# A change to a kernel

A Trainium2 kernel in Tile for eight cores. Each change is traced through the code before it is run; then its result is given, and at the end why.

## The inputs

From the reference program:

~~~python
kernel_name = 'mk_xattn_seq_d1_seqx_r8_237627'
_drawn_inputs = setup_float32
def setup_float32(seed: int=0):
    np.random.seed(seed)
    _w = jnp.asarray
    def _rec_inputs():
        import jax
        import jax.numpy as jnp
        _rk = jax.random.key(0)
        x = -0.0002928 + 1 * jax.random.normal(jax.random.fold_in(_rk, 1), (64, 64, 256), jnp.float32)
        _lenS = 64 - jax.random.randint(jax.random.fold_in(_rk, 7), (64,), 0, max(1, 64 // 4) + 1, jnp.int32)
        _lenS2 = 64 - jax.random.randint(jax.random.fold_in(_rk, 8), (64,), 0, max(1, 64 // 4) + 1, jnp.int32)
        _ctx_2048P = jax.random.normal(jax.random.fold_in(_rk, 11), (64, 16, 256), jnp.float32)
        _ctx_2048c = jax.random.dirichlet(jax.random.fold_in(_rk, 511), 0.3 * jnp.ones((16,), jnp.float32), (64, 64))
        _ctx_2048t = jnp.einsum('bsk,bkd->bsd', _ctx_2048c, _ctx_2048P)
        _ctx_2048t = _ctx_2048t * jax.lax.rsqrt(jnp.mean(jnp.square(_ctx_2048t)) + 1e-12) * 0.953939
        ctx_2048 = -1.39393e-06 + 0.999914 * (_ctx_2048t + 0.3 * jax.random.normal(jax.random.fold_in(_rk, 611), (64, 64, 256), jnp.float32))
        return (x, ctx_2048)
    x, ctx_2048 = _rec_inputs()
    def _L0_xattn_setup():
        import jax, jax.numpy as jnp
        import numpy as np
        N, C, S, S2, H, CTX = (4, 64, 256, 256, 8, 64)
        EPS = 1e-05
        key = jax.random.key(0)
        ks = jax.random.split(key, 6)
        sd = lambda fan: 1.0 / np.sqrt(fan)
        return {'input': jax.random.normal(ks[0], (N, C, S), jnp.float32), 'context': jax.random.normal(ks[1], (N, CTX, S2), jnp.float32), 'gamma': jnp.ones((C,), jnp.float32), 'beta': jnp.zeros((C,), jnp.float32), 'Wq': jax.random.normal(ks[2], (C * H, C), jnp.float32) * sd(C), 'bq': jnp.zeros((C * H,), jnp.float32), 'Wkv': jax.random.normal(ks[3], (C * H * 2, CTX), jnp.float32) * sd(CTX), 'bkv': jnp.zeros((C * H * 2,), jnp.float32), 'Wo': jax.random.normal(ks[4], (C, C * H), jnp.float32) * sd(C * H), 'bo': jnp.zeros((C,), jnp.float32)}
    _L0_xattn_all = _L0_xattn_setup()
    _L0_xattn_in = {k: v for k, v in _L0_xattn_all.items() if k in ('gamma', 'beta', 'Wq', 'bq', 'Wkv', 'bkv', 'Wo', 'bo')}
    del _L0_xattn_all
    return {'x': x, 'ctx_2048': ctx_2048, 'L0_xattn_gamma': _L0_xattn_in['gamma'], 'L0_xattn_beta': _L0_xattn_in['beta'], 'L0_xattn_Wq': _L0_xattn_in['Wq'], 'L0_xattn_bq': _L0_xattn_in['bq'], 'L0_xattn_Wkv': _L0_xattn_in['Wkv'], 'L0_xattn_bkv': _L0_xattn_in['bkv'], 'L0_xattn_Wo': _L0_xattn_in['Wo'], 'L0_xattn_bo': _L0_xattn_in['bo']}
def setup_float32(seed=0):
    import zlib
    import numpy as np
    out = dict(_drawn_inputs(seed))
    spreads = {'L0_xattn_gamma': (1.0, 0.2),
     'L0_xattn_beta': (0.0, 0.1),
     'L0_xattn_bq': (0.0, 0.1),
     'L0_xattn_bkv': (0.0, 0.1),
     'L0_xattn_bo': (0.0, 0.1)}
    factors = {}
    for name, (base, spread) in spreads.items():
        noise = np.random.default_rng([zlib.crc32(name.encode()), seed]).standard_normal(out[name].shape)
        drawn = base * np.exp(spread * noise) if base else spread * noise
        out[name] = jnp.asarray(drawn.astype(out[name].dtype))
    for name, factor in factors.items():
        out[name] = (out[name] * factor).astype(out[name].dtype)
    return out
def setup_inputs():
    return {k: jnp.asarray(v).astype(jnp.bfloat16) for k, v in setup_float32(0).items()}
~~~

## The kernel

This version passes the check below.

~~~python
from contextlib import ExitStack
from concourse import bass, mybir
BF16 = mybir.dt.bfloat16
F32 = mybir.dt.float32
ALU = mybir.AluOpType
ACTF = mybir.ActivationFunctionType
ENG = mybir.EngineType
CORES = ("core_a", "core_b", "hbm")
def input_shard_spec():
    return {"x": (CORES, None, None), "ctx_2048": (CORES, None, None)}
def col2(v):
    a = v[:]
    return bass.AP(tensor=a.tensor, offset=a.offset, ap=[[0, 2], [1, 64], [1, 1]])
def kernel(tc, ins, outs):
    nc = tc.nc
    x, ctx = ins["x"], ins["ctx_2048"]
    gamma, beta = ins["L0_xattn_gamma"], ins["L0_xattn_beta"]
    wq, bq = ins["L0_xattn_Wq"], ins["L0_xattn_bq"]
    wkv, bkv = ins["L0_xattn_Wkv"], ins["L0_xattn_bkv"]
    wo, bo = ins["L0_xattn_Wo"], ins["L0_xattn_bo"]
    out = outs[0]
    with ExitStack() as es:
        const = es.enter_context(tc.sbuf_pool(name="const", bufs=1))
        work = es.enter_context(tc.sbuf_pool(name="work", bufs=3))
        ps_s = es.enter_context(tc.psum_pool(name="ps_s", bufs=2))
        ps_z = es.enter_context(tc.psum_pool(name="ps_z", bufs=1))
        ps_t = es.enter_context(tc.psum_pool(name="ps_t", bufs=1))
        ps_g = es.enter_context(tc.psum_pool(name="ps_g", bufs=1))
        es.enter_context(tc.manual_schedule(engines={ENG.PE, ENG.DVE, ENG.Activation, ENG.SP, ENG.Pool}))
        x_sb = const.tile([128, 4, 256], BF16, name="x_sb")
        nc.sync.dma_start(out=x_sb[:, 0, :], in_=x[0:2].rearrange("t c s -> (t c) s"))
        nc.sync.dma_start(out=x_sb[:, 1:4, :], in_=x[2:8].rearrange("(j t) c s -> (t c) j s", t=2))
        wq_sb = const.tile([128, 4, 64], BF16, name="wq_sb")
        nc.sync.dma_start(out=wq_sb[:], in_=wq[:, :].rearrange("(h p) c -> p h c", p=128))
        wk_sb = const.tile([128, 4, 64], BF16, name="wk_sb")
        nc.sync.dma_start(out=wk_sb[:], in_=wkv[0:512, :].rearrange("(h p) c -> p h c", p=128))
        gb_sb = const.tile([128, 2], BF16, name="gb_sb")
        nc.sync.dma_start(out=gb_sb[:, 0:1], in_=col2(gamma))
        ctxd = const.tile([128, 8, 256], BF16, name="ctxd")
        for dup in range(2):
            nc.sync.dma_start(out=ctxd[64 * dup : 64 * dup + 64, 0:2], in_=ctx[0:2].rearrange("b d s -> d b s"))
        for dup in range(2):
            nc.sync.dma_start(out=ctxd[64 * dup : 64 * dup + 64, 2:8], in_=ctx[2:8].rearrange("b d s -> d b s"))
        wv_sb = const.tile([128, 4, 64], BF16, name="wv_sb")
        nc.sync.dma_start(out=wv_sb[:], in_=wkv[512:1024, :].rearrange("(h p) c -> p h c", p=128))
        wo_sb = const.tile([64, 512], BF16, name="wo_sb")
        nc.sync.dma_start(out=wo_sb[:], in_=wo[:, :])
        bq_sb = const.tile([128, 4], BF16, name="bq_sb")
        beta_sb = const.tile([128, 64], BF16, name="beta_sb")
        nc.gpsimd.dma_start(out=beta_sb[:], in_=bass.AP(tensor=beta[:].tensor, offset=beta[:].offset, ap=[[0, 128], [1, 64]]))
        nc.gpsimd.dma_start(out=bq_sb[:], in_=bq[:].rearrange("(h p) -> p h", p=128))
        bv_sb = const.tile([128, 4], BF16, name="bv_sb")
        nc.sync.dma_start(out=bv_sb[:], in_=bkv[512:1024].rearrange("(h p) -> p h", p=128))
        nc.sync.dma_start(out=gb_sb[:, 1:2], in_=col2(bo))
        one = const.tile([128, 2], F32, name="one")
        nc.vector.memset(one[:, 0:1], 1.0)
        nc.vector.memset(one[:, 1:2], 1e-5)
        junk = const.tile([128, 256], BF16, name="junk")
        nc.scalar.activation(out=junk[:, 0:1], in_=one[:, 0:1], func=ACTF.Sqrt)
        warm = const.tile([128, 512], BF16, name="warm")
        nc.vector.memset(warm[:], 1.0)
        blk = const.tile([128, 3, 128], F32, name="blk")
        a_sb = [const.tile([128, 2, 2, 128], BF16, name=f"a_sb{hq}") for hq in range(2)]
        nc.vector.memset(blk[:], 0.0)
        nc.vector.memset(blk[0:64, 0, :], 1.0 / 16384)
        nc.vector.memset(blk[64:128, 1, :], 1.0 / 16384)
        nc.vector.memset(blk[0:64, 2, 0:64], 1.0 / 16384)
        nc.vector.memset(blk[64:128, 2, 64:128], 1.0 / 16384)
        nc.vector.memset(a_sb[0][:], 0.0)
        nc.vector.memset(a_sb[1][:], 0.0)
        ident = const.tile([128, 128], BF16, name="ident")
        nc.gpsimd.memset(ident[:], 1.0)
        nc.gpsimd.affine_select(
            out=ident[:], in_=ident[:], pattern=[[-1, 128]], compare_op=ALU.is_equal,
            fill=0.0, base=0, channel_multiplier=1,
        )
        ctxT = const.tile([128, 8, 2, 65], BF16, name="ctxT")
        nc.gpsimd.memset(ctxT[:, :, :, 64:65], 1.0)
        w_ps = ps_s.tile([128, 2, 512], F32, name="s_ps")
        for _ in range(7):
            nc.tensor.matmul(w_ps[:, 0, :], lhsT=warm[:, 0:128], rhs=warm[:], start=True, stop=True)
        st = const.tile([128, 4, 2], F32, name="st")
        for j in range(4):
            nc.scalar.activation(out=junk[:], in_=x_sb[:, j, :], func=ACTF.Square, accum_out=st[:, j, 1:2])
            nc.vector.tensor_reduce(out=st[:, j, 0:1], in_=x_sb[:, j, :], op=ALU.add, axis=mybir.AxisListType.X)
        gbf = const.tile([128, 2], F32, name="gbf")
        nc.vector.tensor_copy(out=gbf[:, 0:1], in_=gb_sb[:, 0:1])
        qb_t = const.tile([128, 4, 64], F32, name="qb_t")
        nc.gpsimd.tensor_tensor(out=qb_t[:], in0=wq_sb[:], in1=beta_sb[:].unsqueeze(1).to_broadcast([128, 4, 64]), op=ALU.mult)
        for w in (32, 16, 8, 4, 2, 1):
            nc.gpsimd.tensor_tensor(out=qb_t[:, :, 0:w], in0=qb_t[:, :, 0:w], in1=qb_t[:, :, w : 2 * w], op=ALU.add)
        qb_b = const.tile([128, 4], BF16, name="qb_b")
        nc.gpsimd.tensor_tensor(out=qb_b[:], in0=qb_t[:, :, 0], in1=bq_sb[:], op=ALU.add)
        a_ps = ps_s.tile([128, 2, 512], F32, name="s_ps")
        small = ps_t.tile([128, 32], F32, name="t_ps")
        def fold(hp):
            for par in range(2):
                r = slice(64 * par, 64 * par + 64)
                for t in range(2):
                    nc.tensor.matmul(
                        a_ps[64 * t : 64 * t + 64, par, 64 * hp : 64 * hp + 64],
                        lhsT=wq_sb[r, hp, :], rhs=wk_sb[r, hp, :], start=True, stop=True,
                    )
        def fold_out(hq, t, eng):
            r = slice(64 * t, 64 * t + 64)
            dst = a_sb[hq][r, t].rearrange("p h (a d) -> p a h d", a=2)
            src = a_ps[r, :, 128 * hq : 128 * hq + 128].rearrange("p a (h d) -> p a h d", h=2)
            if eng is nc.scalar:
                nc.scalar.activation(out=dst, in_=src, func=ACTF.Identity, scale=gbf[r, 0:1])
            else:
                nc.vector.tensor_scalar(out=dst, in0=src, scalar1=gbf[r, 0:1], scalar2=None, op0=ALU.mult)
        fold(0)
        fold(1)
        nc.tensor.matmul(small[:, 0:2], lhsT=blk[:, 0, :], rhs=st[:, 0, :], start=True, stop=True)
        nc.tensor.matmul(small[:, 2:4], lhsT=blk[:, 1, :], rhs=st[:, 0, :], start=True, stop=True)
        nc.tensor.matmul(small[:, 4:10], lhsT=blk[:, 2, :], rhs=st[:, 1:4, :].rearrange("p a b -> p (a b)"), start=True, stop=True)
        fold(2)
        fold(3)
        fold_out(0, 0, nc.scalar)
        nv = const.tile([128, 5], F32, name="nv")
        rs = const.tile([128, 5], F32, name="rs")
        nm = const.tile([128, 5], F32, name="nm")
        for i in range(5):
            nc.vector.tensor_scalar(
                out=nv[:, i : i + 1], in0=small[:, 2 * i : 2 * i + 1], scalar1=small[:, 2 * i : 2 * i + 1],
                scalar2=small[:, 2 * i + 1 : 2 * i + 2], op0=ALU.mult, op1=ALU.subtract,
            )
        nc.vector.tensor_scalar(out=nv[:], in0=nv[:], scalar1=0.0, scalar2=None, op0=ALU.min)
        nc.scalar.activation(out=rs[:], in_=nv[:], func=ACTF.Sqrt, scale=-1.0, bias=one[:, 1:2])
        nc.scalar.activation(out=junk[:, 0:1], in_=one[:, 0:1], func=ACTF.Exp)
        fold_out(1, 0, nc.vector)
        for hp in range(2):
            nc.tensor.matmul(small[:, 16 + hp : 17 + hp], lhsT=a_sb[0][:, 0, hp, :], rhs=warm[:, 0:1], start=True, stop=True)
        for hp in range(4):
            for par in range(2):
                r = slice(64 * par, 64 * par + 64)
                nc.tensor.matmul(small[r, 12 + hp : 13 + hp], lhsT=wk_sb[r, hp, :], rhs=qb_b[r, hp : hp + 1], start=True, stop=True)
        gs = [[const.tile([128, 2, 2, 256], BF16, name=f"g{j}_{hq}") for hq in range(2)] for j in range(4)]
        nb = const.tile([128, 2, 4], F32, name="nb")
        us = const.tile([128, 8], F32, name="us")
        def first(g_ps, t, hq):
            for hi in range(2):
                nc.tensor.matmul(g_ps[:, 256 * hi : 256 * hi + 256], lhsT=a_sb[hq][:, t, hi, :], rhs=x_sb[:, 0, :], start=True, stop=True)
        def first_out(g_ps, t, hq):
            for hi in range(2):
                hp = 2 * hq + hi
                nc.vector.tensor_scalar(
                    out=gs[0][hq][:, t, hi, :], in0=g_ps[:, 256 * hi : 256 * hi + 256],
                    scalar1=rs[:, t : t + 1], scalar2=nb[:, t, hp : hp + 1], op0=ALU.mult, op1=ALU.add,
                )
        g0 = ps_g.tile([128, 512], F32, name="g_ps")
        first(g0, 0, 0)
        for hp in range(2):
            nc.tensor.matmul(small[:, 18 + hp : 19 + hp], lhsT=a_sb[1][:, 0, hp, :], rhs=warm[:, 0:1], start=True, stop=True)
        g1 = ps_z.tile([128, 2, 512], F32, name="z_ps")
        first(g1[:, 0, :], 0, 1)
        nc.vector.reciprocal(out=rs[:], in_=rs[:])
        nc.vector.tensor_copy(out=us[:], in_=small[:, 12:20])
        mu = small[:, 0:10].rearrange("p (i k) -> p i k", k=2)[:, :, 0]
        nc.vector.scalar_tensor_tensor(out=nm[:], in0=mu, scalar=-1.0, in1=rs[:], op0=ALU.mult, op1=ALU.mult)
        for t in range(2):
            nc.vector.scalar_tensor_tensor(
                out=nb[:, t, :], in0=us[:, 4:8], scalar=nm[:, t : t + 1], in1=us[:, 0:4], op0=ALU.mult, op1=ALU.add,
            )
        first_out(g0, 0, 0)
        xn = const.tile([128, 4, 256], BF16, name="xn")
        for j in range(1, 4):
            nc.gpsimd.tensor_scalar(
                out=xn[:, j, :], in0=x_sb[:, j, :], scalar1=rs[:, j + 1 : j + 2], scalar2=nm[:, j + 1 : j + 2],
                op0=ALU.mult, op1=ALU.add,
            )
        woT = const.tile([128, 4, 64], BF16, name="woT")
        bt_sb = const.tile([128, 4, 64], BF16, name="bt_sb")
        ob = const.tile([128, 1], F32, name="ob")
        def context(b0, b1):
            c_ps = ps_t.tile([128, 8, 64], BF16, name="t_ps")
            for i in range(2 * (b1 - b0)):
                b, kt = b0 + i // 2, i % 2
                nc.tensor.transpose(c_ps[:, i, :], ctxd[0:64, b, 128 * kt : 128 * kt + 128], ident[0:64, 0:64])
            nc.vector.tensor_copy(
                out=ctxT[:, b0:b1, :, 0:64], in_=c_ps[:, 0 : 2 * (b1 - b0), :].rearrange("p (b k) d -> p b k d", k=2),
            )
        def out_weights():
            w_ps = ps_t.tile([128, 4, 64], BF16, name="t_ps")
            for hp in range(4):
                nc.tensor.transpose(w_ps[:, hp, :], wo_sb[:, 128 * hp : 128 * hp + 128], ident[0:64, 0:64])
            nc.vector.tensor_copy(out=woT[:], in_=w_ps[:])
        def out_fold():
            b_ps = ps_g.tile([128, 4, 64], F32, name="g_ps")
            for hp in range(4):
                for par in range(2):
                    r = slice(64 * par, 64 * par + 64)
                    nc.tensor.matmul(b_ps[r, hp, :], lhsT=wv_sb[r, hp, :], rhs=woT[r, hp, :], start=True, stop=True)
            nc.vector.tensor_copy(out=bt_sb[:], in_=b_ps[:])
            o_ps = ps_t.tile([128, 1], F32, name="t_ps")
            for hp in range(4):
                for t in range(2):
                    nc.tensor.matmul(o_ps[64 * t : 64 * t + 64, :], lhsT=woT[:, hp, :], rhs=bv_sb[:, hp : hp + 1], start=hp == 0, stop=hp == 3)
            nc.vector.tensor_copy(out=gbf[:, 1:2], in_=gb_sb[:, 1:2])
            nc.vector.tensor_tensor(out=ob[:], in0=o_ps[:], in1=gbf[:, 1:2], op=ALU.add)
        res = [const.tile([128, 256], BF16, name=f"res{j}") for j in range(4)]
        every = [const.tile([128, 8, 256], BF16, name=f"every{j}") for j in range(4)]
        zt = [const.tile([128, 4, 256], BF16, name=f"zt{b}") for b in range(8)]
        p_t, z_t, zn_t = {}, {}, {}
        def scores(n):
            u, kt = n // 2, n % 2
            b, hq = u // 2, u % 2
            s_ps = ps_s.tile([128, 2, 512], F32, name="s_ps")
            for par in range(2):
                r = slice(64 * par, 64 * par + 64)
                nc.tensor.matmul(
                    s_ps[:, par, :], lhsT=ctxd[r, b, 128 * kt : 128 * kt + 128],
                    rhs=gs[b // 2][hq][r, b % 2].rearrange("p h q -> p (h q)"), start=True, stop=True,
                )
            p = p_t[n] = work.tile([128, 2, 2, 256], BF16, name="p", bufs=5)
            nc.scalar.activation(
                out=p[:].rearrange("p a h q -> p (a h q)"), in_=s_ps[:].rearrange("p a c -> p (a c)"), func=ACTF.Exp, scale=0.125,
            )
        def values(u):
            b = u // 2
            z = ps_z.tile([128, 2, 512], F32, name="z_ps")
            for qt in range(2):
                for hi in range(2):
                    for par in range(2):
                        for kt in range(2):
                            c = 65 * (2 * hi + par)
                            nc.tensor.matmul(
                                z[:, qt, c : c + 65], lhsT=p_t[2 * u + kt][:, par, hi, 128 * qt : 128 * qt + 128],
                                rhs=ctxT[:, b, kt, :], start=kt == 0, stop=kt == 1,
                            )
            zv = z[:, :, 0:260].rearrange("p t (h d) -> p t h d", d=65)
            rc = work.tile([128, 2, 4], F32, name="rc")
            nc.vector.reciprocal(out=rc[:], in_=zv[:, :, :, 64])
            zn = zn_t[u] = work.tile([128, 2, 4, 64], BF16, name="zn")
            nc.vector.tensor_tensor(out=zn[:], in0=zv[:, :, :, 0:64], in1=rc[:].unsqueeze(3).to_broadcast([128, 2, 4, 64]), op=ALU.mult)
        def turn(u):
            b, hq = u // 2, u % 2
            t_ps = ps_t.tile([128, 2, 256], BF16, name="t_ps")
            for qt in range(2):
                for hi in range(2):
                    nc.tensor.transpose(
                        t_ps[:, hi, 128 * qt : 128 * qt + 128],
                        zn_t[u][:, qt, 2 * hi : 2 * hi + 2, :].rearrange("p a d -> p (a d)"), ident[:],
                    )
            nc.vector.tensor_copy(out=zt[b][:, 2 * hq : 2 * hq + 2, :], in_=t_ps[:])
        def project(j, hp):
            g_ps = ps_g.tile([128, 2, 256], F32, name="g_ps")
            for t in range(2):
                nc.tensor.matmul(g_ps[:, t, :], lhsT=a_sb[hp // 2][:, t, hp % 2, :], rhs=xn[:, j, :], start=True, stop=True)
            nc.vector.tensor_scalar(out=gs[j][hp // 2][:, :, hp % 2, :], in0=g_ps[:], scalar1=us[:, hp : hp + 1], scalar2=None, op0=ALU.add)
        o_v = out[:, :, :].rearrange("(r j t) c s -> j t c r s", r=8, t=2)
        def finish(j, ts=(0, 1)):
            f_ps = ps_g.tile([128, 256], F32, name="g_ps")
            for hp in range(4):
                for t in ts:
                    nc.tensor.matmul(f_ps[64 * t : 64 * t + 64, :], lhsT=bt_sb[:, hp, :], rhs=zt[2 * j + t][:, hp, :], start=hp == 0, stop=hp == 3)
            r = slice(64 * ts[0], 64 * ts[-1] + 64)
            nc.vector.scalar_tensor_tensor(out=res[j][r], in0=f_ps[r], scalar=ob[r], in1=x_sb[r, j, :], op0=ALU.add, op1=ALU.add)
        def send(j):
            inc = cc.remote_dma_broadcast_einops(every[j][:], res[j][:], remote_sem=cc.sems[j], repeat="R p f -> S p R f")
            cc.wait_inc(cc.sems[j], inc, acquire=[every[j][:]])
            nc.sync.dma_start(out=o_v[j, 0], in_=every[j][0:64])
            nc.sync.dma_start(out=o_v[j, 1], in_=every[j][64:128])
        with tc.collective(replica_groups=[list(range(8))], shared_outs=[e[:] for e in every], sems=4) as cc:
            scores(0)
            scores(1)
            fold_out(0, 1, nc.vector)
            first_out(g1[:, 0, :], 0, 1)
            fold_out(1, 1, nc.vector)
            scores(2)
            context(0, 2)
            first(g1[:, 1, :], 1, 0)
            first_out(g1[:, 1, :], 1, 0)
            g2 = ps_g.tile([128, 512], F32, name="g_ps")
            first(g2, 1, 1)
            first_out(g2, 1, 1)
            project(1, 0)
            for u in range(16):
                if 2 * u + 3 < 32:
                    scores(2 * u + 3)
                values(u)
                if u >= 1:
                    turn(u - 1)
                if u == 1:
                    context(2, 6)
                if u == 2:
                    context(6, 8)
                if u == 3:
                    out_weights()
                if u == 4:
                    out_fold()
                if u < 11:
                    project((u + 1) // 4 + 1, (u + 1) % 4)
                if u in (7, 11, 14):
                    j = (7, 11, 14).index(u)
                    finish(j)
                    send(j)
                if 2 * u + 4 < 32:
                    scores(2 * u + 4)
            turn(15)
            finish(3)
            send(3)
~~~

## The check

Each version is built for the chip and then run in the instruction-level simulator with its race detector on. The run must end, and the outputs must be finite and agree with the reference within bounds. A version can fail by a data race, a semaphore race, a deadlock, NaN or inf, wrong values, a read of memory that it has not written, or a refusal by the build. The simulator fills memory that was never written with NaN and refuses most reads of bytes that still belong to an earlier tile. Tile gives a tile its slot at its first write; tiles of one tag take their slots in the order in which the code first writes them, while other ready work may be reordered; a deadlock over slots is found when the kernel is built.

## Change 1, to the kernel above

~~~diff
--- before.py
+++ after.py
@@ -24,8 +24,7 @@
         work = es.enter_context(tc.sbuf_pool(name="work", bufs=3))
         ps_s = es.enter_context(tc.psum_pool(name="ps_s", bufs=2))
         ps_z = es.enter_context(tc.psum_pool(name="ps_z", bufs=1))
-        ps_t = es.enter_context(tc.psum_pool(name="ps_t", bufs=1))
-        ps_g = es.enter_context(tc.psum_pool(name="ps_g", bufs=1))
+        ps_b = es.enter_context(tc.psum_pool(name="ps_b", bufs=1))
         es.enter_context(tc.manual_schedule(engines={ENG.PE, ENG.DVE, ENG.Activation, ENG.SP, ENG.Pool}))
         x_sb = const.tile([128, 4, 256], BF16, name="x_sb")
         nc.sync.dma_start(out=x_sb[:, 0, :], in_=x[0:2].rearrange("t c s -> (t c) s"))
@@ -60,14 +59,14 @@
         warm = const.tile([128, 512], BF16, name="warm")
         nc.vector.memset(warm[:], 1.0)
         blk = const.tile([128, 3, 128], F32, name="blk")
-        a_sb = [const.tile([128, 2, 2, 128], BF16, name=f"a_sb{hq}") for hq in range(2)]
         nc.vector.memset(blk[:], 0.0)
         nc.vector.memset(blk[0:64, 0, :], 1.0 / 16384)
         nc.vector.memset(blk[64:128, 1, :], 1.0 / 16384)
         nc.vector.memset(blk[0:64, 2, 0:64], 1.0 / 16384)
         nc.vector.memset(blk[64:128, 2, 64:128], 1.0 / 16384)
-        nc.vector.memset(a_sb[0][:], 0.0)
-        nc.vector.memset(a_sb[1][:], 0.0)
+        a_sb = [const.tile([128, 2, 2, 128], BF16, name=f"a_sb{hq}") for hq in range(2)]
+        nc.gpsimd.memset(a_sb[0][:], 0.0)
+        nc.gpsimd.memset(a_sb[1][:], 0.0)
         ident = const.tile([128, 128], BF16, name="ident")
         nc.gpsimd.memset(ident[:], 1.0)
         nc.gpsimd.affine_select(
@@ -77,22 +76,30 @@
         ctxT = const.tile([128, 8, 2, 65], BF16, name="ctxT")
         nc.gpsimd.memset(ctxT[:, :, :, 64:65], 1.0)
         w_ps = ps_s.tile([128, 2, 512], F32, name="s_ps")
-        for _ in range(7):
-            nc.tensor.matmul(w_ps[:, 0, :], lhsT=warm[:, 0:128], rhs=warm[:], start=True, stop=True)
+        small = w_ps[:, 1, 0:32]
+        a_ps = ps_z.tile([128, 2, 512], F32, name="z_ps")
+        bank = [ps_b.tile([128, 512], F32, name=f"bank{i}") for i in range(2)]
+        def spin(n):
+            for _ in range(n):
+                nc.tensor.matmul(w_ps[:, 0, :], lhsT=warm[:, 0:128], rhs=warm[:], start=True, stop=True)
         st = const.tile([128, 4, 2], F32, name="st")
-        for j in range(4):
+        sm = const.tile([128, 5, 2], F32, name="sm")
+        m2 = const.tile([128, 5], F32, name="m2")
+        nv = const.tile([128, 5], F32, name="nv")
+        rs = const.tile([128, 5], F32, name="rs")
+        nm = const.tile([128, 5], F32, name="nm")
+        gbf = const.tile([128, 2], F32, name="gbf")
+        qb_t = const.tile([128, 4, 64], F32, name="qb_t")
+        qb_f = const.tile([128, 4], F32, name="qb_f")
+        qb_b = const.tile([128, 4], BF16, name="qb_b")
+        gs = [[const.tile([128, 2, 2, 256], BF16, name=f"g{j}_{hq}") for hq in range(2)] for j in range(4)]
+        nb = const.tile([128, 2, 4], F32, name="nb")
+        us = const.tile([128, 8], F32, name="us")
+        xn = const.tile([128, 4, 256], BF16, name="xn")
+        def square(j):
             nc.scalar.activation(out=junk[:], in_=x_sb[:, j, :], func=ACTF.Square, accum_out=st[:, j, 1:2])
+        def total(j):
             nc.vector.tensor_reduce(out=st[:, j, 0:1], in_=x_sb[:, j, :], op=ALU.add, axis=mybir.AxisListType.X)
-        gbf = const.tile([128, 2], F32, name="gbf")
-        nc.vector.tensor_copy(out=gbf[:, 0:1], in_=gb_sb[:, 0:1])
-        qb_t = const.tile([128, 4, 64], F32, name="qb_t")
-        nc.gpsimd.tensor_tensor(out=qb_t[:], in0=wq_sb[:], in1=beta_sb[:].unsqueeze(1).to_broadcast([128, 4, 64]), op=ALU.mult)
-        for w in (32, 16, 8, 4, 2, 1):
-            nc.gpsimd.tensor_tensor(out=qb_t[:, :, 0:w], in0=qb_t[:, :, 0:w], in1=qb_t[:, :, w : 2 * w], op=ALU.add)
-        qb_b = const.tile([128, 4], BF16, name="qb_b")
-        nc.gpsimd.tensor_tensor(out=qb_b[:], in0=qb_t[:, :, 0], in1=bq_sb[:], op=ALU.add)
-        a_ps = ps_s.tile([128, 2, 512], F32, name="s_ps")
-        small = ps_t.tile([128, 32], F32, name="t_ps")
         def fold(hp):
             for par in range(2):
                 r = slice(64 * par, 64 * par + 64)
@@ -109,95 +116,123 @@
                 nc.scalar.activation(out=dst, in_=src, func=ACTF.Identity, scale=gbf[r, 0:1])
             else:
                 nc.vector.tensor_scalar(out=dst, in0=src, scalar1=gbf[r, 0:1], scalar2=None, op0=ALU.mult)
+        def colsum(hq):
+            for hi in range(2):
+                c = 16 + 2 * hq + hi
+                nc.tensor.matmul(small[:, c : c + 1], lhsT=a_sb[hq][:, 0, hi, :], rhs=warm[:, 0:1], start=True, stop=True)
+        def first(t, hq, bk):
+            for hi in range(2):
+                nc.tensor.matmul(bank[bk][:, 256 * hi : 256 * hi + 256], lhsT=a_sb[hq][:, t, hi, :], rhs=x_sb[:, 0, :], start=True, stop=True)
+        def first_out(t, hq, bk):
+            nc.vector.scalar_tensor_tensor(
+                out=gs[0][hq][:, t], in0=bank[bk][:].rearrange("p (h q) -> p h q", h=2), scalar=rs[:, t : t + 1],
+                in1=nb[:, t, 2 * hq : 2 * hq + 2].unsqueeze(2).to_broadcast([128, 2, 256]), op0=ALU.mult, op1=ALU.add,
+            )
+        spin(4)
+        square(0)
+        total(0)
+        nc.gpsimd.tensor_tensor(out=qb_t[:], in0=wq_sb[:], in1=beta_sb[:].unsqueeze(1).to_broadcast([128, 4, 64]), op=ALU.mult)
+        total(1)
+        for j in range(1, 4):
+            square(j)
+        for t in range(2):
+            nc.tensor.matmul(small[:, 2 * t : 2 * t + 2], lhsT=blk[:, t, :], rhs=st[:, 0, :], start=True, stop=True)
+        spin(1)
+        nc.vector.tensor_copy(out=sm[:, 0:2, :], in_=small[:, 0:4].rearrange("p (i k) -> p i k", k=2))
+        total(2)
+        nc.vector.tensor_tensor(out=m2[:, 0:2], in0=sm[:, 0:2, 0], in1=sm[:, 0:2, 0], op=ALU.mult)
+        nc.vector.tensor_copy(out=gbf[:, 0:1], in_=gb_sb[:, 0:1])
+        nc.vector.tensor_tensor(out=nv[:, 0:2], in0=m2[:, 0:2], in1=sm[:, 0:2, 1], op=ALU.subtract)
+        nc.vector.tensor_reduce(out=qb_f[:], in_=qb_t[:], op=ALU.add, axis=mybir.AxisListType.X)
+        nc.vector.tensor_scalar(out=nv[:, 0:2], in0=nv[:, 0:2], scalar1=0.0, scalar2=None, op0=ALU.min)
+        nc.scalar.activation(out=rs[:, 0:2], in_=nv[:, 0:2], func=ACTF.Sqrt, scale=-1.0, bias=one[:, 1:2])
+        nc.scalar.activation(out=junk[:, 0:1], in_=one[:, 0:1], func=ACTF.Exp)
         fold(0)
         fold(1)
-        nc.tensor.matmul(small[:, 0:2], lhsT=blk[:, 0, :], rhs=st[:, 0, :], start=True, stop=True)
-        nc.tensor.matmul(small[:, 2:4], lhsT=blk[:, 1, :], rhs=st[:, 0, :], start=True, stop=True)
-        nc.tensor.matmul(small[:, 4:10], lhsT=blk[:, 2, :], rhs=st[:, 1:4, :].rearrange("p a b -> p (a b)"), start=True, stop=True)
-        fold(2)
-        fold(3)
-        fold_out(0, 0, nc.scalar)
-        nv = const.tile([128, 5], F32, name="nv")
-        rs = const.tile([128, 5], F32, name="rs")
-        nm = const.tile([128, 5], F32, name="nm")
-        for i in range(5):
-            nc.vector.tensor_scalar(
-                out=nv[:, i : i + 1], in0=small[:, 2 * i : 2 * i + 1], scalar1=small[:, 2 * i : 2 * i + 1],
-                scalar2=small[:, 2 * i + 1 : 2 * i + 2], op0=ALU.mult, op1=ALU.subtract,
-            )
-        nc.vector.tensor_scalar(out=nv[:], in0=nv[:], scalar1=0.0, scalar2=None, op0=ALU.min)
-        nc.scalar.activation(out=rs[:], in_=nv[:], func=ACTF.Sqrt, scale=-1.0, bias=one[:, 1:2])
-        nc.scalar.activation(out=junk[:, 0:1], in_=one[:, 0:1], func=ACTF.Exp)
-        fold_out(1, 0, nc.vector)
-        for hp in range(2):
-            nc.tensor.matmul(small[:, 16 + hp : 17 + hp], lhsT=a_sb[0][:, 0, hp, :], rhs=warm[:, 0:1], start=True, stop=True)
+        nc.vector.tensor_tensor(out=qb_b[:], in0=qb_f[:], in1=bq_sb[:], op=ALU.add)
+        fold_out(0, 0, nc.vector)
         for hp in range(4):
             for par in range(2):
                 r = slice(64 * par, 64 * par + 64)
                 nc.tensor.matmul(small[r, 12 + hp : 13 + hp], lhsT=wk_sb[r, hp, :], rhs=qb_b[r, hp : hp + 1], start=True, stop=True)
-        gs = [[const.tile([128, 2, 2, 256], BF16, name=f"g{j}_{hq}") for hq in range(2)] for j in range(4)]
-        nb = const.tile([128, 2, 4], F32, name="nb")
-        us = const.tile([128, 8], F32, name="us")
-        def first(g_ps, t, hq):
-            for hi in range(2):
-                nc.tensor.matmul(g_ps[:, 256 * hi : 256 * hi + 256], lhsT=a_sb[hq][:, t, hi, :], rhs=x_sb[:, 0, :], start=True, stop=True)
-        def first_out(g_ps, t, hq):
-            for hi in range(2):
-                hp = 2 * hq + hi
-                nc.vector.tensor_scalar(
-                    out=gs[0][hq][:, t, hi, :], in0=g_ps[:, 256 * hi : 256 * hi + 256],
-                    scalar1=rs[:, t : t + 1], scalar2=nb[:, t, hp : hp + 1], op0=ALU.mult, op1=ALU.add,
-                )
-        g0 = ps_g.tile([128, 512], F32, name="g_ps")
-        first(g0, 0, 0)
-        for hp in range(2):
-            nc.tensor.matmul(small[:, 18 + hp : 19 + hp], lhsT=a_sb[1][:, 0, hp, :], rhs=warm[:, 0:1], start=True, stop=True)
-        g1 = ps_z.tile([128, 2, 512], F32, name="z_ps")
-        first(g1[:, 0, :], 0, 1)
-        nc.vector.reciprocal(out=rs[:], in_=rs[:])
-        nc.vector.tensor_copy(out=us[:], in_=small[:, 12:20])
-        mu = small[:, 0:10].rearrange("p (i k) -> p i k", k=2)[:, :, 0]
-        nc.vector.scalar_tensor_tensor(out=nm[:], in0=mu, scalar=-1.0, in1=rs[:], op0=ALU.mult, op1=ALU.mult)
+        fold(2)
+        fold(3)
+        nc.vector.reciprocal(out=rs[:, 0:2], in_=rs[:, 0:2])
+        colsum(0)
+        nc.vector.scalar_tensor_tensor(out=nm[:, 0:2], in0=sm[:, 0:2, 0], scalar=-1.0, in1=rs[:, 0:2], op0=ALU.mult, op1=ALU.mult)
+        first(0, 0, 0)
+        nc.vector.tensor_copy(out=us[:, 0:6], in_=small[:, 12:18])
         for t in range(2):
             nc.vector.scalar_tensor_tensor(
-                out=nb[:, t, :], in0=us[:, 4:8], scalar=nm[:, t : t + 1], in1=us[:, 0:4], op0=ALU.mult, op1=ALU.add,
-            )
-        first_out(g0, 0, 0)
-        xn = const.tile([128, 4, 256], BF16, name="xn")
+                out=nb[:, t, 0:2], in0=us[:, 4:6], scalar=nm[:, t : t + 1], in1=us[:, 0:2], op0=ALU.mult, op1=ALU.add,
+            )
+        for hi in range(2):
+            src = bank[0][:, 256 * hi : 256 * hi + 256]
+            if hi == 0:
+                nc.vector.tensor_scalar(
+                    out=gs[0][0][:, 0, hi, :], in0=src, scalar1=rs[:, 0:1], scalar2=nb[:, 0, hi : hi + 1], op0=ALU.mult, op1=ALU.add,
+                )
+            else:
+                nc.scalar.activation(out=gs[0][0][:, 0, hi, :], in_=src, func=ACTF.Identity, scale=rs[:, 0:1], bias=nb[:, 0, hi : hi + 1])
+        fold_out(1, 0, nc.vector)
+        total(3)
+        colsum(1)
+        first(0, 1, 1)
+        nc.tensor.matmul(small[:, 4:10], lhsT=blk[:, 2, :], rhs=st[:, 1:4, :].rearrange("p a b -> p (a b)"), start=True, stop=True)
+        nc.vector.tensor_copy(out=us[:, 6:8], in_=small[:, 18:20])
+        for t in range(2):
+            nc.vector.scalar_tensor_tensor(
+                out=nb[:, t, 2:4], in0=us[:, 6:8], scalar=nm[:, t : t + 1], in1=us[:, 2:4], op0=ALU.mult, op1=ALU.add,
+            )
+        nc.vector.tensor_copy(out=sm[:, 2:5, :], in_=small[:, 4:10].rearrange("p (i k) -> p i k", k=2))
+        v3, y3, t3 = nv[:, 2:5], rs[:, 2:5], m2[:, 2:5]
+        nc.gpsimd.tensor_tensor(out=t3, in0=sm[:, 2:5, 0], in1=sm[:, 2:5, 0], op=ALU.mult)
+        nc.gpsimd.tensor_tensor(out=v3, in0=sm[:, 2:5, 1], in1=t3, op=ALU.subtract)
+        nc.gpsimd.tensor_scalar(out=v3, in0=v3, scalar1=0.0, scalar2=1e-5, op0=ALU.max, op1=ALU.add)
+        nc.gpsimd.tensor_scalar(
+            out=y3.bitcast(mybir.dt.int32), in0=v3.bitcast(mybir.dt.int32), scalar1=-0.5, scalar2=1597463007.0,
+            op0=ALU.mult, op1=ALU.add,
+        )
+        for _ in range(3):
+            nc.gpsimd.tensor_tensor(out=t3, in0=y3, in1=y3, op=ALU.mult)
+            nc.gpsimd.tensor_tensor(out=t3, in0=t3, in1=v3, op=ALU.mult)
+            nc.gpsimd.tensor_scalar(out=t3, in0=t3, scalar1=-0.5, scalar2=1.5, op0=ALU.mult, op1=ALU.add)
+            nc.gpsimd.tensor_tensor(out=y3, in0=y3, in1=t3, op=ALU.mult)
+        nc.gpsimd.tensor_tensor(out=nm[:, 2:5], in0=sm[:, 2:5, 0], in1=y3, op=ALU.mult)
         for j in range(1, 4):
             nc.gpsimd.tensor_scalar(
                 out=xn[:, j, :], in0=x_sb[:, j, :], scalar1=rs[:, j + 1 : j + 2], scalar2=nm[:, j + 1 : j + 2],
-                op0=ALU.mult, op1=ALU.add,
+                op0=ALU.mult, op1=ALU.subtract,
             )
         woT = const.tile([128, 4, 64], BF16, name="woT")
         bt_sb = const.tile([128, 4, 64], BF16, name="bt_sb")
         ob = const.tile([128, 1], F32, name="ob")
+        turned = bank[1][:, 256:512].bitcast(BF16)
         def context(b0, b1):
-            c_ps = ps_t.tile([128, 8, 64], BF16, name="t_ps")
-            for i in range(2 * (b1 - b0)):
+            n = 2 * (b1 - b0)
+            c_ps = turned[:, 0 : 64 * n].rearrange("p (i d) -> p i d", d=64)
+            for i in range(n):
                 b, kt = b0 + i // 2, i % 2
                 nc.tensor.transpose(c_ps[:, i, :], ctxd[0:64, b, 128 * kt : 128 * kt + 128], ident[0:64, 0:64])
-            nc.vector.tensor_copy(
-                out=ctxT[:, b0:b1, :, 0:64], in_=c_ps[:, 0 : 2 * (b1 - b0), :].rearrange("p (b k) d -> p b k d", k=2),
-            )
+            nc.vector.tensor_copy(out=ctxT[:, b0:b1, :, 0:64], in_=c_ps.rearrange("p (b k) d -> p b k d", k=2))
         def out_weights():
-            w_ps = ps_t.tile([128, 4, 64], BF16, name="t_ps")
+            w = turned[:, 0:256].rearrange("p (h c) -> p h c", c=64)
             for hp in range(4):
-                nc.tensor.transpose(w_ps[:, hp, :], wo_sb[:, 128 * hp : 128 * hp + 128], ident[0:64, 0:64])
-            nc.vector.tensor_copy(out=woT[:], in_=w_ps[:])
+                nc.tensor.transpose(w[:, hp, :], wo_sb[:, 128 * hp : 128 * hp + 128], ident[0:64, 0:64])
+            nc.vector.tensor_copy(out=woT[:], in_=w)
         def out_fold():
-            b_ps = ps_g.tile([128, 4, 64], F32, name="g_ps")
+            f = bank[0][:, 256:512].rearrange("p (h c) -> p h c", c=64)
             for hp in range(4):
                 for par in range(2):
                     r = slice(64 * par, 64 * par + 64)
-                    nc.tensor.matmul(b_ps[r, hp, :], lhsT=wv_sb[r, hp, :], rhs=woT[r, hp, :], start=True, stop=True)
-            nc.vector.tensor_copy(out=bt_sb[:], in_=b_ps[:])
-            o_ps = ps_t.tile([128, 1], F32, name="t_ps")
+                    nc.tensor.matmul(f[r, hp, :], lhsT=wv_sb[r, hp, :], rhs=woT[r, hp, :], start=True, stop=True)
+            nc.vector.tensor_copy(out=bt_sb[:], in_=f)
+            o = bank[0][:, 256:257]
             for hp in range(4):
                 for t in range(2):
-                    nc.tensor.matmul(o_ps[64 * t : 64 * t + 64, :], lhsT=woT[:, hp, :], rhs=bv_sb[:, hp : hp + 1], start=hp == 0, stop=hp == 3)
+                    nc.tensor.matmul(o[64 * t : 64 * t + 64, :], lhsT=woT[:, hp, :], rhs=bv_sb[:, hp : hp + 1], start=hp == 0, stop=hp == 3)
             nc.vector.tensor_copy(out=gbf[:, 1:2], in_=gb_sb[:, 1:2])
-            nc.vector.tensor_tensor(out=ob[:], in0=o_ps[:], in1=gbf[:, 1:2], op=ALU.add)
+            nc.vector.tensor_tensor(out=ob[:], in0=o, in1=gbf[:, 1:2], op=ALU.add)
         res = [const.tile([128, 256], BF16, name=f"res{j}") for j in range(4)]
         every = [const.tile([128, 8, 256], BF16, name=f"every{j}") for j in range(4)]
         zt = [const.tile([128, 4, 256], BF16, name=f"zt{b}") for b in range(8)]
@@ -216,9 +251,10 @@
             nc.scalar.activation(
                 out=p[:].rearrange("p a h q -> p (a h q)"), in_=s_ps[:].rearrange("p a c -> p (a c)"), func=ACTF.Exp, scale=0.125,
             )
+        z_ps, rc_t = {}, {}
         def values(u):
             b = u // 2
-            z = ps_z.tile([128, 2, 512], F32, name="z_ps")
+            z = z_ps[u] = ps_z.tile([128, 2, 512], F32, name="z_ps")
             for qt in range(2):
                 for hi in range(2):
                     for par in range(2):
@@ -228,29 +264,32 @@
                                 z[:, qt, c : c + 65], lhsT=p_t[2 * u + kt][:, par, hi, 128 * qt : 128 * qt + 128],
                                 rhs=ctxT[:, b, kt, :], start=kt == 0, stop=kt == 1,
                             )
-            zv = z[:, :, 0:260].rearrange("p t (h d) -> p t h d", d=65)
-            rc = work.tile([128, 2, 4], F32, name="rc")
-            nc.vector.reciprocal(out=rc[:], in_=zv[:, :, :, 64])
+            rc = rc_t[u] = work.tile([128, 2, 4], F32, name="rc")
+            nc.vector.reciprocal(out=rc[:], in_=z[:, :, 0:260].rearrange("p t (h d) -> p t h d", d=65)[:, :, :, 64])
+        def scale(u):
+            zv = z_ps[u][:, :, 0:260].rearrange("p t (h d) -> p t h d", d=65)
             zn = zn_t[u] = work.tile([128, 2, 4, 64], BF16, name="zn")
-            nc.vector.tensor_tensor(out=zn[:], in0=zv[:, :, :, 0:64], in1=rc[:].unsqueeze(3).to_broadcast([128, 2, 4, 64]), op=ALU.mult)
+            nc.vector.tensor_tensor(out=zn[:], in0=zv[:, :, :, 0:64], in1=rc_t[u][:].unsqueeze(3).to_broadcast([128, 2, 4, 64]), op=ALU.mult)
         def turn(u):
             b, hq = u // 2, u % 2
-            t_ps = ps_t.tile([128, 2, 256], BF16, name="t_ps")
+            t_ps = turned.rearrange("p (h q) -> p h q", h=2)
             for qt in range(2):
                 for hi in range(2):
                     nc.tensor.transpose(
                         t_ps[:, hi, 128 * qt : 128 * qt + 128],
                         zn_t[u][:, qt, 2 * hi : 2 * hi + 2, :].rearrange("p a d -> p (a d)"), ident[:],
                     )
-            nc.vector.tensor_copy(out=zt[b][:, 2 * hq : 2 * hq + 2, :], in_=t_ps[:])
+            nc.vector.tensor_copy(out=zt[b][:, 2 * hq : 2 * hq + 2, :], in_=t_ps)
         def project(j, hp):
-            g_ps = ps_g.tile([128, 2, 256], F32, name="g_ps")
             for t in range(2):
-                nc.tensor.matmul(g_ps[:, t, :], lhsT=a_sb[hp // 2][:, t, hp % 2, :], rhs=xn[:, j, :], start=True, stop=True)
-            nc.vector.tensor_scalar(out=gs[j][hp // 2][:, :, hp % 2, :], in0=g_ps[:], scalar1=us[:, hp : hp + 1], scalar2=None, op0=ALU.add)
+                r = slice(64 * t, 64 * t + 64)
+                nc.tensor.matmul(bank[t][:, 0:256], lhsT=a_sb[hp // 2][r, t, hp % 2, :], rhs=xn[r, j, :], start=True, stop=True)
+        def project_out(j, hp):
+            for t in range(2):
+                nc.vector.tensor_scalar(out=gs[j][hp // 2][:, t, hp % 2, :], in0=bank[t][:, 0:256], scalar1=us[:, hp : hp + 1], scalar2=None, op0=ALU.add)
         o_v = out[:, :, :].rearrange("(r j t) c s -> j t c r s", r=8, t=2)
         def finish(j, ts=(0, 1)):
-            f_ps = ps_g.tile([128, 256], F32, name="g_ps")
+            f_ps = bank[0][:, 256:512]
             for hp in range(4):
                 for t in ts:
                     nc.tensor.matmul(f_ps[64 * t : 64 * t + 64, :], lhsT=bt_sb[:, hp, :], rhs=zt[2 * j + t][:, hp, :], start=hp == 0, stop=hp == 3)
@@ -264,39 +303,41 @@
         with tc.collective(replica_groups=[list(range(8))], shared_outs=[e[:] for e in every], sems=4) as cc:
             scores(0)
             scores(1)
+            first_out(0, 1, 1)
             fold_out(0, 1, nc.vector)
-            first_out(g1[:, 0, :], 0, 1)
-            fold_out(1, 1, nc.vector)
             scores(2)
             context(0, 2)
-            first(g1[:, 1, :], 1, 0)
-            first_out(g1[:, 1, :], 1, 0)
-            g2 = ps_g.tile([128, 512], F32, name="g_ps")
-            first(g2, 1, 1)
-            first_out(g2, 1, 1)
-            project(1, 0)
+            first(1, 0, 0)
+            fold_out(1, 1, nc.vector)
+            first_out(1, 0, 0)
             for u in range(16):
                 if 2 * u + 3 < 32:
                     scores(2 * u + 3)
                 values(u)
                 if u >= 1:
                     turn(u - 1)
-                if u == 1:
-                    context(2, 6)
-                if u == 2:
-                    context(6, 8)
-                if u == 3:
-                    out_weights()
-                if u == 4:
-                    out_fold()
-                if u < 11:
-                    project((u + 1) // 4 + 1, (u + 1) % 4)
-                if u in (7, 11, 14):
-                    j = (7, 11, 14).index(u)
-                    finish(j)
-                    send(j)
+                scale(u)
+                if u == 0:
+                    first(1, 1, 0)
+                    first_out(1, 1, 0)
+                if 1 <= u < 12:
+                    project_out((u - 1) // 4 + 1, (u - 1) % 4)
                 if 2 * u + 4 < 32:
                     scores(2 * u + 4)
+                if u < 11:
+                    project(u // 4 + 1, u % 4)
+                if u == 1:
+                    context(2, 4)
+                if u == 2:
+                    context(4, 8)
+                if u == 11:
+                    project(3, 3)
+                    project_out(3, 3)
+                    out_weights()
+                    out_fold()
+                if u in (12, 13, 14):
+                    finish(u - 12)
+                    send(u - 12)
             turn(15)
             finish(3)
             send(3)
~~~

### Trace

1. Hunks in order.
 - Pools: `ps_t` and `ps_g` are replaced by `ps_b`.
 - Memsets of `a_sb` move from VectorE to GpSimd.
 - `small` becomes `w_ps[:, 1, 0:32]`, `a_ps` moves to tag `z_ps`, and `bank0`, `bank1` become permanent PSUM tiles.
 - Statistics are split. Pair 0 goes through VectorE and a Sqrt; pairs 1 to 3 go through a GpSimd bit-trick inverse root into `rs[:, 2:5]`.
 - `first` and `first_out` take a bank index. `turned` is the upper half of bank 1.
 - `out_fold` and `finish` use the upper half of bank 0.
 - `values` is split into `values` and `scale`.
 - `project` contracts 64 rows into `bank[t][:, 0:256]`, and `project_out` evacuates it.
 - The main loop is reordered: `project_out`, then `scores(2u+4)`, then `project`; `out_weights`, `out_fold` and `finish` come later.

2. PSUM space. `ps_s` has 2 slots of [128, 2, 512] F32, which is 4 banks. `ps_z` is 2 banks and `bank0`, `bank1` are 2 banks. The total is 8 of 8, so it fits exactly.

3. Does `small` inside `w_ps` outlive its slot? `w_ps` is first written by `spin(4)`. The last readers of `small` are `us[:, 6:8]` from `small[:, 18:20]` and `sm[:, 2:5, :]` from `small[:, 4:10]`, both issued before the collective block. The release can happen, so there is no cycle.

4. `a_ps` in the `z_ps` slot: its last readers are `fold_out(0, 1, ...)` and `fold_out(1, 1, ...)`, both before `values(0)`, which is the next first write of that tag. `values(u+1)` waits for `scale(u)`, issued in trip u. No cycle.

5. Accumulate flags in the shared banks. The Trainium skill's PSUM page says a `first_mm` matmul clears bits over the whole bank in the written quadrants. The multi-matmul groups are `finish` and the `o` part of `out_fold` in bank 0, and the `kt` pairs in `values`. Each is issued on TensorE without another group in its bank and quadrants between its matmuls; t=0 and t=1 in `finish` write different quadrants. No partial sum is lost.

6. Row tiles into one bank. The new `project` uses rows 64t to 64t+63 as contraction and writes `bank[t]`, so the two row tiles have separate banks. `scores` keeps par in separate banks. `out_fold` has row tile par and output partitions of the same par, hence distinct quadrants. This closes on the indices.

7. Statistics. `nv[:, 0:2]` is mean squared minus mean of squares, clipped at 0 from above; Sqrt with scale -1 and bias 1e-5, then reciprocal, gives the inverse deviation. For pairs 1 to 3, `v3` is positive variance plus 1e-5. The int32 view times -0.5 plus 1597463007.0 is the usual seed. Fp32 rounding of values near 1e9 costs under a hundred units in the bit pattern, and three Newton steps repair that. `nm[:, 2:5]` is +mean·rs, and `xn` uses `op1=ALU.subtract`, so the sign agrees. GpSimd reads `sm`, in SBUF, and not `small`.

8. `a_sb` zeros: `fold_out` writes quadrant half t only, and `first` contracts 128 rows, so the other half must be zero; the GpSimd memsets precede in program order and Tile orders them. `project` reads only `a_sb[..][r, t]`, which is written.

9. `turned` holds 512 bf16. `context(4, 8)` has n = 8, so 512 elements; `turn` uses 2×256. Both fit. `ctxT` for b=2,3 is filled at u=1 and b=4..7 at u=2; `values(4)` is the first reader of b=2. Fine.

10. Are the `gs` tiles written before `scores` reads them? `scores(n)` uses `u, kt = n // 2, n % 2`, `b, hq = u // 2, u % 2`, and `rhs=gs[b // 2][hq][r, b % 2].rearrange("p h q -> p (h q)")`, so both values of hi are read: hp = 2hq and 2hq+1.
 - j=0: `scores(0..1)` reads `gs[0][0][:, 0]`, written by the tensor_scalar and activation pair. `scores(2)` needs `first_out(0, 1, 1)`, earlier. `scores(4)` at the end of u=0 needs `first_out(1, 0, 0)`, before the loop. `scores(6)` at u=1 needs `first_out(1, 1, 0)`, issued at u=0. All good.

11. j=1. `project(u // 4 + 1, u % 4)` issues (1,0), (1,1), (1,2), (1,3) at u = 0, 1, 2, 3, at the end of each trip. `project_out((u - 1) // 4 + 1, (u - 1) % 4)` writes `gs[1]` for hp 0, 1, 2, 3 at u = 1, 2, 3, 4.
 - `scores(8)` is issued at u=2 (2u+4 = 8): n=8 gives u'=4, b=2, hq=0, needing hp 0 and 1. `project_out(1, 1)` is earlier in the same trip. Good.
 - `scores(10)` is issued at u=3: u'=5, b=2, hq=1, reading `gs[1][1][r, 0]` for hi 0 and 1, so hp 2 and 3. `project_out(1, 2)` is issued earlier at u=3, but `project(1, 3)` comes after `scores(10)` in that trip and `project_out(1, 3)` only at u=4.
 So `gs[1][1][:, 0, 1, :]` is read with no prior writer.

12. Does anything else fill those bytes or move the read? `gs` tiles are `const` tiles with unique names `g{j}_{hq}`, with no memset and only `project_out` writing j=1. The kernel has `manual_schedule` over all the engines. A dependency tracker would see the read first and the write second, which is a write-after-read edge that holds the write back. So it is no race, and the read always precedes the write. The bytes are NaN-filled.
 The passing code used `project((u + 1) // 4 + 1, (u + 1) % 4)`, writing (1,3) at u=2, one trip before `scores(10)`; the change delays it by two trips.

13. The same recurs: `scores(18)` at u=7 needs (2,3), written at u=8. `scores(26)` at u=11 needs (3,3), while `project(3, 3)` and its `project_out` follow it in that trip.

14. Remaining places. `finish(0)` at u=12 comes after `out_fold` at u=11; `finish(2)` at u=14 reads `zt[4]`, `zt[5]`, last written by `turn(11)` at u=12. `finish(3)` follows `turn(15)`. No fault.

15. Weighing. Steps 2 to 9 and 14 close. Step 11 is certain on every schedule: `scores(10)` streams 256 columns never written. The first event is that read of unwritten SBUF; if it is not refused as such, it shows as NaN through Exp. The forecast is a failure by a never-written read, with NaN as the alternative label.

Verdict before the run: it reads memory that it has not written, or goes out of bounds (chance of passing: 3 in 100).

### Result

The version failed with a data race.

~~~text
concourse.bass_interp.WorkerRaceCondition: Worker process crashed during simulation: 1 (exit code 1), 2 (exit code 1), 3 (exit code 1), 4 (exit code 1), 5 (exit code 1), 6 (exit code 1), 7 (exit code 1), 8 (exit code 1)
Worker 1 raised bass_rust.PsumBankConflict: PSUM bank conflict (core 0): PE WRITE(bank1_161) and the earlier PE WRITE(bank1_161) both use PSUM bank 7, partitions 0-31, and nothing orders them: the earlier instruction is PE instruction #201 and engine PE is only synchronized with PE instructions through #193. PSUM collision: two Tensor Engine matmuls from different row tiles (stationary operands at SBUF partitions 64 and 0, tiling mode 64x128) write the same PSUM bank quadrant (partitions 0-127 and 0-127) without ordering. The PE array runs different row tiles of one tiling mode concurrently; o [cut]
Prior Instruction I-397 :  PE Matmult wait:S[DVE_88]>=44 out=[dt.float32@bank1_161_set:[[512, 128], [1, 256]]] in=[dt.bfloat16@xn_182_set+65792:[[1024, 64], [1, 256]], dt.bfloat16@a_sb0_149_set+33152:[[512, 64], [1, 128]]] start_tensor_calc=True stop_tensor_calc=True tile_size=(64, 128) tile_position=(64, 0) ldweights=False  layer=timed_kernel
Current Instruction I-398 :  PE Matmult out=[dt.bfloat16@bank1_161_set+512:[[1024, 128], [1, 64]]] in=[dt.bfloat16@ident_153_set:[[128, 64], [1, 64]], dt.bfloat16@ctxd_120_set+512:[[2048, 64], [1, 128]]] start_tensor_calc=True stop_tensor_calc=True is_transpose=True tile_size=(64, 128) tile_position=(0, 0) ldweights=False  layer=timed_kernel
Prior Instruction Traceback:
File "kernel.py", line 328, in kernel
project(u // 4 + 1, u % 4)
File "kernel.py", line 286, in project
nc.tensor.matmul(bank[t][:, 0:256], lhsT=a_sb[hp // 2][r, t, hp % 2, :], rhs=xn[r, j, :], start=True, stop=True)
~~~

## Trying a fix

The cut message names two TensorE writes into bank 7. I-397, the t=1 matmul of `project`, takes stationary rows 64-127; I-398, a transpose of `context(2, 4)`, takes `ctxd[0:64]`. Both use tiling mode 64x128 and `bank1`. At u=1 the change places the call straight after `project`, with no read of the bank between; queue order does not order row tiles. `context(4, 8)` repeats it at u=2. `ctxd` holds a second copy on rows 64-127, so transposing that keeps one row tile without moving a call. Step 11's fault is still hidden: `scores(10)` precedes `project_out(1, 3)`, likewise `scores(18)` and `scores(26)`. Each projection must come one trip earlier, `project(1, 0)` after `first_out(1, 1, 0)` because `first` fills bank 0.

~~~diff
--- before.py
+++ after.py
@@ -214,5 +214,5 @@
             for i in range(n):
                 b, kt = b0 + i // 2, i % 2
-                nc.tensor.transpose(c_ps[:, i, :], ctxd[0:64, b, 128 * kt : 128 * kt + 128], ident[0:64, 0:64])
+                nc.tensor.transpose(c_ps[:, i, :], ctxd[64:128, b, 128 * kt : 128 * kt + 128], ident[64:128, 64:128])
             nc.vector.tensor_copy(out=ctxT[:, b0:b1, :, 0:64], in_=c_ps.rearrange("p (b k) d -> p b k d", k=2))
         def out_weights():
@@ -321,10 +321,11 @@
                     first(1, 1, 0)
                     first_out(1, 1, 0)
-                if 1 <= u < 12:
-                    project_out((u - 1) // 4 + 1, (u - 1) % 4)
+                    project(1, 0)
+                if u < 12:
+                    project_out(u // 4 + 1, u % 4)
                 if 2 * u + 4 < 32:
                     scores(2 * u + 4)
                 if u < 11:
-                    project(u // 4 + 1, u % 4)
+                    project((u + 1) // 4 + 1, (u + 1) % 4)
                 if u == 1:
                     context(2, 4)
@@ -332,6 +333,4 @@
                     context(4, 8)
                 if u == 11:
-                    project(3, 3)
-                    project_out(3, 3)
                     out_weights()
                     out_fold()
~~~

`context` and the t=1 projection now share row tile 64. `project_out(j, 3)` lands at u=3, 7 and 11, before `scores(10)`, `scores(18)` and `scores(26)`. `out_weights` still reads rows 0-63 into bank 1, but waits for VectorE reads that follow `project(3, 3)`. No space is added. The remaining risk is a fault beyond the first stop, such as the 128-row `turn` behind a 64-row projection or the inverse-root values; that order already ran at u=1 without a report. Chance of passing: 83 in 100.

The patched version passed the check.

The run passed with both parts in, the other copy of `ctxd` and the earlier projections, so neither is proven alone, and the patched version was not run on a chip. The patch cures the fault. "Each projection must come one trip earlier" is false: only the hp 3 ones were late. It gives up the gap of a trip between `project(1, 0)` and its evacuation. Calling `context` ahead of `project` should also mend the clash, since the write to bank 1 would then wait for VectorE's copy out of that bank; that order was not run.

## Why change 1 failed

The deciding rule stands in the message and in the Trainium skill's PSUM page: different row tiles of one tiling mode run concurrently and may not write one bank quadrant together. Disjoint columns do not help, and queue order does not separate them.

Before the change, `context` wrote a `ps_t` tile and `project` a `ps_g` tile, in different banks, and `project` contracted all 128 rows.

The hazard is real on a chip: for two such TensorE writes that page reports error 1004, or silently wrong sums for narrow outputs.

The trace in hindsight. Step 6 went wrong. It checked row tiles only within one function, concluding that `project` "writes `bank[t]`, so the two row tiles have separate banks", and never asked what else writes bank 1. Step 9 measured `turned` for size alone, though step 1 had set down that it is the upper half of bank 1. Placing each `project` beside the `context` that follows it in the same trip would have shown the clash.

The fault in steps 11 to 13 holds by the code, but no run reached it. The bank conflict at u=1 comes two trips before `scores(10)`, so step 15 ranked wrongly. The patched version does not have it: with `project(1, 0)` inside the first trip, `project_out(u // 4 + 1, u % 4)` writes (1,3) at u=3, ahead of `scores(10)`.

To carry over. When separate PSUM tiles are merged into halves of one bank or a matmul is cut to fewer than 128 contraction rows, list every TensorE writer of that bank with its start row and row count, and look for any two on different row tiles of one tiling mode that write a shared quadrant with no wait between them for the first to complete.
